# A change to a kernel

A Trainium2 kernel in raw Bass. Each change is traced through the code before it is run; then its result is given, and at the end why.

## The inputs

From the reference program:

~~~python
kernel_name = 'mk_xattn_seq_d2_seqx_r4_9b0c7c'
~~~

The reference program's inputs, by name, type and shape:

~~~text
x: float32 [16, 256, 256]
ctx_1024: float32 [16, 77, 256]
mask_BxS_ff1: float32 [16, 256]
L0_xattn_sa_wq: float32 [256, 256]
L0_xattn_sa_wk: float32 [256, 256]
L0_xattn_sa_wv: float32 [256, 256]
L0_xattn_sa_wo: float32 [256, 256]
L0_xattn_ca_wq: float32 [256, 256]
L0_xattn_ca_wk: float32 [256, 256]
L0_xattn_ca_wv: float32 [256, 256]
L0_xattn_ca_wo: float32 [256, 256]
L0_xattn_ff_w1: float32 [1024, 256]
L0_xattn_ff_b1: float32 [1024]
L0_xattn_ff_w2: float32 [256, 1024]
L0_xattn_ff_b2: float32 [256]
L0_xattn_ln1_g: float32 [256]
L0_xattn_ln1_b: float32 [256]
L0_xattn_ln2_g: float32 [256]
L0_xattn_ln2_b: float32 [256]
L0_xattn_ln3_g: float32 [256]
L0_xattn_ln3_b: float32 [256]
L1_xattn_Wq: float32 [256, 256]
L1_xattn_bq: float32 [256]
L1_xattn_Wk: float32 [256, 256]
L1_xattn_bk: float32 [256]
L1_xattn_Wv: float32 [256, 256]
L1_xattn_bv: float32 [256]
L1_xattn_Wg: float32 [512, 256]
L1_xattn_bg: float32 [256]
~~~

## The kernel

This version passes the check below. Parts that the changes do not touch are left out, as marked.

~~~python
from contextlib import ExitStack
import concourse.bass as bass
from concourse import mybir
F32 = mybir.dt.float32
F32R = mybir.dt.float32r
BF16 = mybir.dt.bfloat16
I32 = mybir.dt.int32
ACT = mybir.ActivationFunctionType
ALU = mybir.AluOpType
AX = mybir.AxisListType
P = 128
B = 16
S = 256
SC = 77
D = 256
H = 16
DH = D // H
F = 1024
KT = D // P
QT = S // P
NT = B * QT
FT = F // P
CT = B * SC
G = 4
SCALE = 1.0 / 16.0
MASK = -1e10
EPS = 1e-6
TINY = 1e-30
ROOT_BITS, ROOT_SLOPE, ROOT_SHIFT = float(0x5F1FFFF9), -0.703952253, 2.38924456 * 0.703952253
TERMS = [(0, 0), (0, 1), (0, 2), (1, 0), (1, 1), (2, 0)]
NTERM = len(TERMS)
KS = NTERM * DH
CB = 6
CCH = [(c * SC, min(CB, B - c) * SC) for c in range(0, B, CB)]
SCE = SC + 1
def f32(ap):
    return ap.bitcast(F32)
def atleast(eng, s, v):
    if not (isinstance(v, int) and v <= 0):
        eng.wait_ge(s, v)
class Sems:
# ... lines 42 to 49 left out
    def __call__(self, name):
        self.n += 1
        self.held.append(self.nc.alloc_semaphore(f"{name}_{self.n}"))
        return self.held[-1]
def mm3(pe, out, a, b, kts, start=True, stop=True):
    last = None
    seq = [(kt, x, y) for kt in kts for x, y in ((0, 0), (1, 0), (0, 1))]
    for n, (kt, x, y) in enumerate(seq):
        last = pe.matmul(out, a(x, kt), b(y, kt), start=start and n == 0, stop=stop and n == len(seq) - 1)
    return last
# ... lines 60 to 63 left out
        def _(pool):
            nc.gpsimd.memset(t.ident[:], 0.0).then_inc(zeroed, 1)
            nc.gpsimd.memset(t.identb[:], 0.0).then_inc(zeroed, 1)
            nc.gpsimd.memset(t.maskb[:], 0.0).then_inc(zeroed, 1)
            pool.wait_ge(zeroed, 3)
            for m in (t.ident, t.identb):
                nc.gpsimd.affine_select(out=m[:], in_=m[:], compare_op=ALU.not_equal, fill=1.0, base=0,
                                        pattern=[[-1, P]], channel_multiplier=1).then_inc(made, 1)
            nc.gpsimd.affine_select(out=t.maskb[:], in_=t.maskb[:], compare_op=ALU.is_ge, fill=MASK, base=0,
                                    pattern=[[0, G], [-1, P]], channel_multiplier=1).then_inc(made, 1)
def context_products(nc, ctx, sem, t, a, sw, d):
    sb = lambda n, s, ty: ctx.enter_context(nc.sbuf_tensor("x_" + n, s, ty))
    ps = lambda n: ctx.enter_context(nc.psum_tensor("x_" + n, [P, 512], F32))
    A = lambda n: a["L0_xattn_" + n]
    NC = len(CCH)
    NTOK = (CT + P - 1) // P
# ... lines 80 to 90 left out
    wqg = sb("wqg", [P, 2, KT, D], F32R)
    parts = sb("parts", [P, 3, B, KT, SC], BF16)
    rest = [sb(f"rest{i}", [P, 512], F32) for i in range(2)]
    fold = sb("fold", [P, B, 2, KT, SCE], F32R)
    vs = [sb(f"vs{i}", [P, H, 2 * DH], F32) for i in range(2)]
    vv = [sb(f"vv{i}", [P, 2, 2 * D], F32R) for i in range(2)]
    colv = sb("colv", [P, 4], F32)
    bgr, bvr = sb("bgr", [1, D], F32), sb("bvr", [1, D], F32)
    rowf, row = sb("rowf", [1, 2 * D], F32), sb("row", [1, 2, 2 * D], F32R)
    cb0 = sb("cb0", [1, 1], F32)
    cbf, cb = sb("cbf", [1, CT], F32), sb("cb", [1, B, 2, SCE], F32R)
    kps, tps, fps = [ps(f"k{i}") for i in range(2)], [ps(f"t{i}") for i in range(2)], [ps(f"f{i}") for i in range(2)]
    vps, vec = ps("v"), ps("vec")
    w_loaded = {n: sem("xw_" + n) for n in raw}
    small, c_loaded = sem("x_small"), [sem("x_ctx") for _ in range(NC)]
    names = ("pads", "ones", "ch", "cl", "wh", "wl", "k", "kp1", "kr", "kp2", "kp3", "wkq", "wkqh", "wkql", "a", "ah", "al", "w2", "w2h", "w2l", "wqg",
             "wqgh", "wqgl", "vec", "colv", "rowa", "rowb", "rowh", "rowl", "cb", "cbf", "cbh", "cbl", "vv", "vvh", "vvl", "vs", "vsc")
    (s_pads, s_ones, s_ch, s_cl, s_wh, s_wl, s_k, s_kp1, s_kr, s_kp2, s_kp3, s_wkq, s_wkqh, s_wkql, s_a, s_ah, s_al, s_w2, s_w2h, s_w2l, s_wqg,
     s_wqgh, s_wqgl, s_vec, s_colv, s_rowa, s_rowb, s_rowh, s_rowl, s_cb, s_cbf, s_cbh, s_cbl, s_vv, s_vvh, s_vvl, s_vs,
     s_vsc) = (sem("x_" + n) for n in names)
    k_stored, a_stored, g_stored, row_stored, cb_stored = (sem("x_stored_" + n) for n in ("k", "a", "g", "row", "cb"))
    vv_stored, vs_stored = [sem("x_vv_stored") for _ in range(2)], [sem("x_v_stored") for _ in range(2)]
# ... lines 113 to 116 left out
    two = lambda v: v[:].rearrange("p (k s) -> p k s", k=KT)
    byb = lambda v, c0, cn: v[:, c0:c0 + cn].rearrange("p (b s) -> p b s", s=SC)
    with nc.Block() as block:
        @block.sync
        def _(sp):
            src = a["ctxT"].rearrange("(k p) c -> p k c", p=P)
            for i, (c0, cn) in enumerate(CCH):
                sp.dma_start(cf[:, :, c0:c0 + cn], src[:, :, c0:c0 + cn]).then_inc(c_loaded[i], 16)
            for n, w in (("cwv", A("ca_wv")), ("wv", a["L1_xattn_Wv"]), ("wg1", a["L1_xattn_Wg"][0:D, :]), ("swq", A("sa_wq")),
                         ("swk", A("sa_wk")), ("swv", A("sa_wv")), ("swo", A("sa_wo"))):
                sp.dma_start(raw[n], lay(w)).then_inc(w_loaded[n], 16)
            for i in range(2):
                sp.dma_start(t.x[i][:], a["xT"][i].rearrange("(k p) s -> p k s", p=P)).then_inc(t.x_loaded[i], 16)
            for n, v in t.rows.items():
                sp.dma_start(v[:], A(n).partition_broadcast(P)).then_inc(small, 16)
            for n, v in t.cols.items():
                sp.dma_start(v[:], a[n + "_col"]).then_inc(small, 16)
            sp.dma_start(t.mask[:], a["maskT"]).then_inc(small, 16)
            for i in range(NTOK):
                r = rows_of(i)
                sp.wait_ge(s_vvl, i + 1)
                sp.dma_start(d.vv[i * P:i * P + r], f32(vv[i % 2][0:r].rearrange("p x c -> p (x c)"))).then_inc(vv_stored[i % 2], 16)
                sp.wait_ge(s_vsc, i + 1)
                sp.dma_start(d.vc[i * P:i * P + r], vs[i % 2][0:r].rearrange("p h c -> p (h c)")).then_inc(vs_stored[i % 2], 16)
            sp.wait_ge(s_wqgl, 1)
            sp.dma_start(d.wqg, f32(wqg[:].rearrange("p x k c -> p (x k c)"))).then_inc(g_stored, 16)
            sp.wait_ge(s_rowl, 1)
            sp.dma_start(d.row, f32(row[:].rearrange("o x c -> o (x c)"))).then_inc(row_stored, 16)
            sp.wait_ge(s_cbl, NC)
            sp.dma_start(d.cb, f32(cb[:].rearrange("o b x s -> o (b x s)"))).then_inc(cb_stored, 16)
            for v in t.x_loaded:
                sp.wait_ge(v, 16)
            for v in (k_stored, a_stored, g_stored, row_stored, cb_stored):
                sp.wait_ge(v, 16)
            for i in range(2):
                sp.wait_ge(vv_stored[i], 16 * (NTOK // 2))
                sp.wait_ge(vs_stored[i], 16 * (NTOK // 2))
            sp.wait_ge(small, 16 * (len(t.rows) + len(t.cols) + 1 + 2))
# ... lines 155 to 217 left out
        def _(act):
            for n, w in (("wkT", a["WkT"]), ("wqT", a["WqT"]), ("cwk", A("ca_wk")), ("wvT", a["WvT"]), ("wg2", a["L1_xattn_Wg"][D:2 * D, :])):
                act.dma_start(raw[n], lay(w)).then_inc(w_loaded[n], 16)
            act.dma_start(bgr[:], a["L1_xattn_bg"].unsqueeze(0)).then_inc(small, 16)
            act.dma_start(bvr[:], a["L1_xattn_bv"].unsqueeze(0)).then_inc(small, 16)
            def weight_high(i):
                n, hi, lo, s = split[i]
                act.wait_ge(w_loaded[n], 16)
                nc.scalar.activation(hi, raw[n], ACT.Copy, scale=s).then_inc(s_wh, 1)
            weight_high(0)
            for c, (c0, cn) in enumerate(CCH):
                act.wait_ge(c_loaded[c], 16)
                nc.scalar.activation(ch[:, :, c0:c0 + cn], cf[:, :, c0:c0 + cn], ACT.Copy).then_inc(s_ch, 1)
            for n in range(KT * NC):
                ot, c = divmod(n, NC)
                c0, cn = CCH[c]
                act.wait_ge(s_k, n + 1)
                nc.scalar.activation(parts[:, 0, c0 // SC:(c0 + cn) // SC, ot, :], byb(kps[n % 2], 0, cn), ACT.Copy).then_inc(s_kp1, 1)
                act.wait_ge(s_kr, n + 1)
                nc.scalar.activation(parts[:, 1, c0 // SC:(c0 + cn) // SC, ot, :], byb(rest[n % 2], 0, cn), ACT.Copy).then_inc(s_kp2, 1)
            act.wait_ge(s_wkq, 1)
            nc.scalar.activation(wkq[0][:], two(fps[0]), ACT.Copy, scale=SCALE).then_inc(s_wkqh, 1)
            act.wait_ge(s_w2, 1)
            nc.scalar.activation(wvv[0][:, :, D:2 * D], two(fps[1]), ACT.Copy).then_inc(s_w2h, 1)
            weight_high(1)
            weight_high(2)
            act.wait_ge(s_colv, 1)
            for n in range(KT * NC):
                ot, c = divmod(n, NC)
                c0, cn = CCH[c]
                act.wait_ge(s_a, n + 1)
                nc.scalar.activation(fold[:, c0 // SC:(c0 + cn) // SC, 0, ot, 0:SC], byb(kps[n % 2], 0, cn), ACT.Identity,
                                     bias=colv[:, ot:ot + 1]).then_inc(s_ah, 1)
            act.wait_ge(s_kp3, KT * NC)
            act.dma_start(d.kc.rearrange("p t b x -> p (t b x)"), parts[:].rearrange("p t b k s -> p (t b k s)")).then_inc(k_stored, 16)
            for c, (c0, cn) in enumerate(CCH):
                act.wait_ge(s_cbf, c + 1)
                nc.scalar.activation(cb[:, c0 // SC:(c0 + cn) // SC, 0, 0:SC], byb(cbf, c0, cn), ACT.Copy).then_inc(s_cbh, 1)
            act.wait_ge(s_rowb, 1)
            nc.scalar.activation(row[:, 0, :], rowf[:], ACT.Copy).then_inc(s_rowh, 1)
            act.wait_ge(s_wqg, 1)
            nc.scalar.activation(wqg[:, 0, :, :], two(fps[0]), ACT.Copy).then_inc(s_wqgh, 1)
            for i in range(NTOK):
                r = rows_of(i)
                act.wait_ge(s_vv, i + 1)
                atleast(act, vv_stored[i % 2], 16 * (i // 2))
                nc.scalar.activation(vv[i % 2][0:r, 0, :], tps[i % 2][0:r, :], ACT.Copy).then_inc(s_vvh, 1)
                if 3 + i < len(split):
                    weight_high(3 + i)
                if i == 1:
                    act.wait_ge(s_al, KT * NC)
                    act.wait_ge(s_pads, 2)
                    act.dma_start(d.fold.rearrange("p b x -> p (b x)"), f32(fold[:].rearrange("p b x k s -> p (b x k s)"))).then_inc(a_stored, 16)
        @block.vector
        def _(dve):
# ... lines 273 to 299 left out
            for n in range(KT * NC):
# ... lines 301 to 303 left out
                nc.vector.scalar_tensor_tensor(fold[:, c0 // SC:(c0 + cn) // SC, 1, ot, 0:SC], byb(kps[n % 2], 0, cn), colv[:, ot:ot + 1],
                                               f32(fold[:, c0 // SC:(c0 + cn) // SC, 0, ot, 0:SC]), ALU.add, ALU.subtract).then_inc(s_al, 1)
            for c, (c0, cn) in enumerate(CCH):
                dve.wait_ge(s_cb, c + 1)
                nc.vector.tensor_scalar(cbf[:, c0:c0 + cn], kps[c % 2][0:1, 0:cn], cb0[:], SCALE, ALU.add, ALU.mult).then_inc(s_cbf, 1)
            for c, (c0, cn) in enumerate(CCH):
                dve.wait_ge(s_cbh, c + 1)
                nc.vector.tensor_tensor(cb[:, c0 // SC:(c0 + cn) // SC, 1, 0:SC], byb(cbf, c0, cn), f32(cb[:, c0 // SC:(c0 + cn) // SC, 0, 0:SC]),
                                        ALU.subtract).then_inc(s_cbl, 1)
            dve.wait_ge(s_rowh, 1)
            nc.vector.tensor_tensor(row[:, 1, :], rowf[:], f32(row[:, 0, :]), ALU.subtract).then_inc(s_rowl, 1)
            dve.wait_ge(s_wqgh, 1)
            nc.vector.tensor_tensor(wqg[:, 1, :, :], two(fps[0]), f32(wqg[:, 0, :, :]), ALU.subtract).then_inc(s_wqgl, 1)
            dve.wait_ge(s_ones, 2)
            for i in range(NTOK):
# ... lines 319 to 327 left out
        def _(pool):
            for v in vs:
                nc.gpsimd.memset(v[:, :, DH:2 * DH], 1.0).then_inc(s_ones, 1)
            nc.gpsimd.memset(f32(fold[:, :, :, :, SC:SCE]), 0.0).then_inc(s_pads, 1)
            nc.gpsimd.memset(f32(cb[:, :, :, SC:SCE]), 0.0).then_inc(s_pads, 1)
            for n in range(KT * NC):
                ot, c = divmod(n, NC)
                c0, cn = CCH[c]
                pool.wait_ge(s_kp2, n + 1)
                nc.gpsimd.tensor_tensor(parts[:, 2, c0 // SC:(c0 + cn) // SC, ot, :], byb(rest[n % 2], 0, cn),
                                        parts[:, 1, c0 // SC:(c0 + cn) // SC, ot, :], ALU.subtract).then_inc(s_kp3, 1)
def cross_feed_forward(nc, ctx, sem, t, b1, b2, ln1, ln2, q_dram, d, w1_dram, w2_dram):
    sb = lambda n, s, d: ctx.enter_context(nc.sbuf_tensor("c_" + n, s, d))
    ps = lambda n: ctx.enter_context(nc.psum_tensor("c_" + n, [P, 512], F32))
    KX = KS + 2
    U, US = 8, 6
    NSTK, NPT, NHID = 3, 4, 3
    ST_LAG, AV_LAG, UP_LAG = 11, 13, 44
    groups = [range(0, 6), range(6, 11), range(11, 16)]
    z1, z2 = sb("z1", [P, QT, D], F32), sb("z2", [P, QT, D], F32)
    xh, xl = sb("xh", [P, KT, S], F32R), sb("xl", [P, KT, S], F32R)
# ... lines 349 to 358 left out
    on = sb("on", [P, 8, 2, DH], F32)
# ... lines 360 to 387 left out
    real = lambda b: 0 <= b < B
    two = lambda v: v[:].rearrange("p (k s) -> p k s", k=KT)
    with nc.Block() as block:
        @block.sync
        def _(sp):
            def store_parts(c):
                sp.wait_ge(s_p3, c + 1)
                sp.dma_start(q_dram[c].rearrange("t (p x) -> p t x", p=P),
                             parts[c % 2][:].rearrange("p t k s -> p t (k s)")).then_inc(stored[c % 2], 16)
            def load_keys(c):
                atleast(sp, s_st, U * (c - NSTK + 1))
                row = 0
                for n in (3, 2, 1):
                    for term in range(n):
                        sp.dma_start(sk[c % NSTK][row + term:row + n * DH:n].rearrange("r h s -> r (h s)"),
                                     d.kc[:, term, c].rearrange("(d e) x -> d e x", d=DH)).then_inc(stacked[c % NSTK], 16)
                    row += n * DH
            def load_values(c):
                atleast(sp, s_av, 4 * (c - NSTK + 1))
                sp.dma_start(vc[c % NSTK][:].rearrange("p h c -> p (h c)"), d.vc[c * SC:(c + 1) * SC]).then_inc(stacked[c % NSTK], 16)
            def load_queries(c):
                sp.wait_ge(stored[c % 2], 16 * (c // 2 + 1))
                src = q_dram[c].rearrange("t (d x) -> t d x", d=DH)
                row = 0
                for term, n in ((0, 3), (1, 2), (2, 1)):
                    sp.dma_start(sq[c % NSTK][row:row + n * DH].rearrange("r h s -> r (h s)"),
                                 src[term].unsqueeze(1).broadcast_to([DH, n, H * S])).then_inc(stacked[c % NSTK], 16)
                    row += n * DH
            for c in range(NSTK):
                load_keys(c)
                load_values(c)
            for c in range(B):
                store_parts(c)
                if c >= NSTK:
                    load_keys(c)
                    load_values(c)
                load_queries(c)
                if c in (1, 3):
                    w, src = ((raw_w1, w1_dram), (raw_w2, w2_dram))[c // 2]
                    sp.dma_start(w[:], src.rearrange("(k p) c -> p k c", p=P)).then_inc(loaded[c // 2], 16)
# ... lines 428 to 462 left out
            def scores(c, u):
                if not real(c) or u >= US:
                    return
                qt, heads = u // 3, groups[u % 3]
                n = US * c + u
                if u == 0:
                    pe.wait_ge(stacked[c % NSTK], 16 * 10 * (c // NSTK + 1))
                atleast(pe, s_max, n)
                for i, h in enumerate(heads):
                    last = mt(s_ps[:, i * SC:(i + 1) * SC], sq[c % NSTK][0:KS, h, qt * P:(qt + 1) * P],
                              sk[c % NSTK][0:KS, h, :], start=True, stop=True, skip_group_check=True)
                last.then_inc(s_s, 1)
# ... lines 475 to 605 left out
            def exps(g):
                if not real(g // U):
                    return
                act.wait_ge(s_st, g + 1)
                atleast(act, s_av, (g - NPT) // 2 + 1)
                nc.scalar.activation(pT[g % NPT][:], st_ps[0:SC, :], ACT.Exp).then_inc(s_exp, 1)
# ... lines 612 to 617 left out
            def weight_high(i):
                src, w, (hi, lo), k = pieces[i]
                act.wait_ge(loaded[w], 16)
                nc.scalar.activation(hi[:, k, :], src[:, k, :], ACT.Copy).then_inc(s_wh, 1)
# ... lines 622 to 695 left out
            def maxes(c, u):
                if not real(c) or u >= US:
                    return
                qt, heads = u // 3, groups[u % 3]
                dve.wait_ge(s_s, US * c + u + 1)
                if u == 0:
                    atleast(dve, s_mt, c - 1)
                nc.vector.tensor_reduce(nm[c % 2][:, QT * heads[0] + qt:QT * heads[-1] + qt + 1:QT],
                                        s_ps[:, 0:len(heads) * SC].rearrange("p (h k) -> p h k", k=SC),
                                        AX.X, ALU.max, negate=True).then_inc(s_max, 1)
# ... lines 706 to 915 left out
def self_attention(nc, ctx, sem, t, wq, wk, wv, wo, x_dram, xT_dram, qk_dram):
    sb = lambda n, s, d: ctx.enter_context(nc.sbuf_tensor("a_" + n, s, d))
    ps = lambda n, c: ctx.enter_context(nc.psum_tensor("a_" + n, [P, c], F32))
    KX = KS + 2
    PAIR_OF_ONES = 1.0 + 0x3F80 / 2.0 ** 23
    U = 12
    NU = U * B
    NSTK, NPT, NVP = 4, 6, 4
    ST_LAG, EXP_LAG, SEL_LAG, AV_LAG = 20, 21, 22, 25
    x = t.x
    xh = [sb(f"xh{i}", [P, KT, S], F32R) for i in range(2)]
    xl = [sb(f"xl{i}", [P, KT, S], F32R) for i in range(2)]
# ... lines 928 to 937 left out
    on = [sb(f"on{i}", [P, 8, 2, DH], F32) for i in range(2)]
# ... lines 939 to 958 left out
    real = lambda b: 0 <= b < B
# ... lines 960 to 970 left out
        def _(sp):
            def load_x(c):
                atleast(sp, s_xl, c - 1)
                sp.dma_start(x[c % 2][:], xT_dram[c].rearrange("(k p) s -> p k s", p=P)).then_inc(x_loaded[c % 2], 16)
            def store_parts(c):
                sp.wait_ge(s_p3, c + 1)
                sp.dma_start(qk_dram[c].rearrange("w t (p x) -> p (w t) x", p=P),
                             parts[c % 2][:].rearrange("p w t k s -> p (w t) (k s)")).then_inc(stored[c % 2], 16)
            def load_stacks(c):
                sp.wait_ge(stored[c % 2], 16 * (c // 2 + 1))
                atleast(sp, s_st, U * (c - NSTK + 1))
                q, k, done = sq[c % NSTK], sk[c % NSTK], stacked[c % NSTK]
                src = qk_dram[c].rearrange("w t (d x) -> w t d x", d=DH)
                row = 0
                for term, n in ((0, 3), (1, 2), (2, 1)):
                    sp.dma_start(q[row:row + n * DH].rearrange("r h s -> r (h s)"),
                                 src[0, term].unsqueeze(1).broadcast_to([DH, n, H * S])).then_inc(done, 16)
                    sp.dma_start(k[row:row + n * DH].rearrange("r h s -> r (h s)"),
                                 src[1, 0:n].rearrange("t d x -> d t x")).then_inc(done, 16)
                    row += n * DH
            for n in range(-2, B):
                if real(n + 4):
                    load_x(n + 4)
                if real(n + 2):
                    store_parts(n + 2)
                    load_stacks(n + 2)
                    if n == 4:
                        for w, src in t.next_weights:
                            sp.dma_start(w[:], src).then_inc(raw_loaded, 16)
                    sp.dma_start(t.res[:, QT * (n + 2):QT * (n + 2) + QT, :], x_dram[n + 2]).then_inc(res_loaded[n % 2], 16)
# ... lines 1001 to 1003 left out
            def scores(g):
                c, u = divmod(g, U)
                if not real(c):
                    return
                qt, heads, w = score_unit(u)
                if u == 0:
                    pe.wait_ge(stacked[c % NSTK], 16 * 6 * (c // NSTK + 1))
                atleast(pe, s_max, g - 1)
                out = s_ps[g % 2]
                diag = out[:].rearrange("p (h k) -> p h k", h=len(heads))[:, :, w - P:w]
                mt(diag, t.identb[:], t.maskb[:, 0:len(heads), :], start=True, stop=False, skip_group_check=True)
                for i, h in enumerate(heads):
                    last = mt(out[:, i * w:(i + 1) * w], sq[c % NSTK][0:KS, h, qt * P:(qt + 1) * P], sk[c % NSTK][0:KS, h, 0:w],
                              start=False, stop=True, skip_group_check=True)
                last.then_inc(s_s, 1)
# ... lines 1019 to 1139 left out
            def exps(g):
                if not real(g // U):
                    return
                act.wait_ge(s_st, g + 1)
                atleast(act, s_av, (g - NPT) // 3 + 1)
                nc.scalar.activation(pT[g % NPT][:], st_ps[g % 2][:], ACT.Exp).then_inc(s_exp, 1)
# ... lines 1146 to 1174 left out
            def maxes(g):
                c, u = divmod(g, U)
                if not real(c):
                    return
                qt, heads, w = score_unit(u)
                dve.wait_ge(s_s, g + 1)
                if u == 0:
                    atleast(dve, s_mt, c - 1)
                nc.vector.tensor_reduce(nm[c % 2][:, QT * heads[0] + qt:QT * heads[-1] + qt + 1:QT],
                                        s_ps[g % 2][:].rearrange("p (h k) -> p h k", h=len(heads)),
                                        AX.X, ALU.max, negate=True).then_inc(s_max, 1)
# ... lines 1186 to 1324 left out
def gated_attention(nc, ctx, sem, t, d, ln, out):
    sb = lambda n, s, ty: ctx.enter_context(nc.sbuf_tensor("g_" + n, s, ty))
    gamma, beta = ln
    ps = lambda n, c: ctx.enter_context(nc.psum_tensor("g_" + n, [P, c], F32))
    ND = 3
    xh = [sb(f"xh{i}", [P, KT, S], F32R) for i in range(3)]
    xl = [sb(f"xl{i}", [P, KT, S], F32R) for i in range(3)]
    fold = [sb(f"fold{i}", [P, 2, KT, SCE], F32R) for i in range(ND)]
    vv = [sb(f"vv{i}", [SCE, 2, 2 * D], F32R) for i in range(ND)]
    cb = sb("cb", [1, B, 2, SCE], F32R)
    wqg = sb("wqg", [P, 2, KT, D], F32R)
    onef, one = sb("onef", [1, P], F32), sb("one", [1, P], F32R)
    z = [sb(f"z{i}", [P, QT, D], F32) for i in range(2)]
    nmr = sb("nmr", [P, NT], F32)
    half_mask = sb("half_mask", [P, NT], F32)
    p_sb = [sb(f"p{i}", [P, QT, SCE], F32) for i in range(2)]
    nmax, sums, rec = sb("nmax", [P, QT], F32), sb("sums", [P, QT], F32), sb("rec", [P, QT], F32)
    pth, ptl = sb("pth", [SCE, QT, P], F32R), sb("ptl", [SCE, QT, P], F32R)
    gate = [sb(f"gate{i}", [P, QT, D], F32) for i in range(2)]
    gated = [sb(f"gated{i}", [P, QT, D], F32) for i in range(2)]
    fin = [sb(f"fin{i}", [P, QT, D], F32) for i in range(2)]
    ht = [ps(f"ht{i}", 512) for i in range(2)]
    sc, pt = ps("sc", 512), ps("pt", 512)
    xo = [ps(f"xo{i}", QT * 2 * D) for i in range(2)]
    names = ("nmr", "half", "onef", "one", "pad", "z", "zg", "h", "ht", "xh", "xl", "sc", "max", "exp", "rec", "p", "pt", "pth", "ptl", "gates", "xo", "fact", "gated", "fin")
    (s_nmr, s_half, s_onef, s_one, s_pad, s_z, s_zg, s_h, s_ht, s_xh, s_xl, s_sc, s_max, s_exp, s_rec, s_p, s_pt, s_pth, s_ptl, s_gates, s_xo, s_fact, s_gated, s_fin) = (sem("g_" + n) for n in names)
    w_loaded, row_loaded = sem("g_weights"), sem("g_row")
    f_loaded, v_loaded = [sem("g_fold") for _ in range(ND)], [sem("g_values") for _ in range(ND)]
    stored = [sem("out_stored") for _ in range(2)]
    steps = range(-3, B + 3)
    real = lambda b: 0 <= b < B
    two = lambda v: v[:].rearrange("p (k s) -> p k s", k=KT)
    with nc.Block() as block:
        @block.sync
        def _(sp):
            def load(c):
                atleast(sp, s_sc, c - ND + 1)
                sp.dma_start(f32(fold[c % ND][:].rearrange("p x k s -> p (x k s)")), d.fold[:, c]).then_inc(f_loaded[c % ND], 16)
                atleast(sp, s_xo, c - ND + 1)
                sp.dma_start(f32(vv[c % ND][0:SC].rearrange("p x c -> p (x c)")), d.vv[c * SC:(c + 1) * SC]).then_inc(v_loaded[c % ND], 16)
            def store(c):
                sp.wait_ge(s_fin, c + 1)
                sp.dma_start(out[c], fin[c % 2][:]).then_inc(stored[c % 2], 16)
            for c in range(ND):
                load(c)
            for c in range(B):
                if c + ND < B:
                    load(c + ND)
                store(c)
            for i in range(2):
                sp.wait_ge(stored[i], 16 * (B // 2))
        @block.tensor
        def _(pe):
            mt = nc.tensor.matmul
            def turn_h(c):
                if not real(c):
                    return
                pe.wait_ge(s_h, c + 1)
                atleast(pe, s_xl, c - 1)
                for kt in range(KT):
                    for qt in range(QT):
                        last = nc.tensor.transpose(ht[c % 2][:, kt * S + qt * P:kt * S + (qt + 1) * P],
                                                   t.res[:, QT * c + qt, kt * P:(kt + 1) * P], t.ident[:])
                last.then_inc(s_ht, 1)
            def scores(c):
                if not real(c):
                    return
                if c == 0:
                    pe.wait_ge(w_loaded, 16 * 2)
                    pe.wait_ge(s_one, 1)
                pe.wait_ge(s_xl, c + 1)
                pe.wait_ge(f_loaded[c % ND], 16 * (c // ND + 1))
                atleast(pe, s_exp, c)
                for qt in range(QT):
                    o = sc[:, qt * SCE:(qt + 1) * SCE]
                    mm3(nc.tensor, o, lambda x, kt: (xh, xl)[x][c % 3][:, kt, qt * P:(qt + 1) * P], lambda y, kt: fold[c % ND][:, y, kt, :], range(KT),
                        stop=False)
                    mt(o, one[:], cb[:, c, 0, :], start=False, stop=False)
                    last = mt(o, one[:], cb[:, c, 1, :], start=False, stop=True)
                last.then_inc(s_sc, 1)
            def turn_p(c):
                if not real(c):
                    return
                pe.wait_ge(s_p, c + 1)
                atleast(pe, s_ptl, c)
                for qt in range(QT):
                    last = nc.tensor.transpose(pt[0:SCE, qt * P:(qt + 1) * P], p_sb[c % 2][:, qt, :], t.ident[:])
                last.then_inc(s_pt, 1)
            def gates(c):
                if not real(c):
                    return
                atleast(pe, s_gated, c - 1)
                for qt in range(QT):
                    last = mm3(nc.tensor, xo[c % 2][:, qt * 2 * D + D:(qt + 1) * 2 * D], lambda x, kt: (xh, xl)[x][c % 3][:, kt, qt * P:(qt + 1) * P],
                               lambda y, kt: wqg[:, y, kt, :], range(KT))
                last.then_inc(s_gates, 1)
            def mix(c):
                if not real(c):
                    return
                if c == 0:
                    pe.wait_ge(row_loaded, 16 * ND)
                pe.wait_ge(s_ptl, c + 1)
                pe.wait_ge(v_loaded[c % ND], 16 * (c // ND + 1))
                for qt in range(QT):
                    for i, (x, y) in enumerate(((0, 0), (1, 0), (0, 1))):
                        last = mt(xo[c % 2][:, qt * 2 * D:(qt + 1) * 2 * D], (pth, ptl)[x][:, qt, :], vv[c % ND][:, y, :], start=False, stop=i == 2,
                                  skip_group_check=True)
                last.then_inc(s_xo, 1)
            for n in steps:
                mix(n - 2)
                scores(n)
                turn_p(n - 1)
                turn_h(n + 1)
                gates(n - 1)
        @block.scalar
        def _(act):
            act.dma_start(f32(wqg[:].rearrange("p x k c -> p (x k c)")), d.wqg).then_inc(w_loaded, 16)
            act.dma_start(f32(cb[:].rearrange("o b x s -> o (b x s)")), d.cb).then_inc(w_loaded, 16)
            for v in vv:
                act.dma_start(f32(v[SC:SCE].rearrange("p x c -> p (x c)")), d.row).then_inc(row_loaded, 16)
            def normed(c):
                if not real(c):
                    return
                atleast(act, s_zg, c - 1)
                for qt in range(QT):
                    n = QT * c + qt
                    last = nc.scalar.activation(z[c % 2][:, qt, :], t.res[:, n, :], ACT.Identity, scale=t.rstd[:, n:n + 1], bias=nmr[:, n:n + 1])
                last.then_inc(s_z, 1)
            def x_high(c):
                if not real(c):
                    return
                act.wait_ge(s_ht, c + 1)
                atleast(act, s_gates, c - 2)
                nc.scalar.activation(xh[c % 3][:], two(ht[c % 2]), ACT.Copy).then_inc(s_xh, 1)
            def exps(c):
                if not real(c):
                    return
                act.wait_ge(s_max, c + 1)
                atleast(act, s_pt, c - 1)
                for qt in range(QT):
                    last = nc.scalar.activation(p_sb[c % 2][:, qt, 0:SC], sc[:, qt * SCE:qt * SCE + SC], ACT.Exp, bias=nmax[:, qt:qt + 1],
                                                accum_out=sums[:, qt:qt + 1])
                last.then_inc(s_exp, 1)
            def p_high(c):
                if not real(c):
                    return
                act.wait_ge(s_pt, c + 1)
                atleast(act, s_xo, c)
                nc.scalar.activation(pth[:], pt[0:SCE, 0:S].rearrange("p (q s) -> p q s", q=QT), ACT.Copy).then_inc(s_pth, 1)
            def gate_tanh(c):
                if not real(c):
                    return
                act.wait_ge(s_xo, c + 1)
                atleast(act, s_gated, c - 1)
                nc.scalar.activation(gate[c % 2][:], xo[c % 2][:].rearrange("p (q c) -> p q c", q=QT)[:, :, D:2 * D], ACT.Tanh, scale=0.5).then_inc(s_fact, 1)
            act.wait_ge(s_nmr, 1)
            act.wait_ge(s_onef, 1)
            nc.scalar.activation(one[:], onef[:], ACT.Copy).then_inc(s_one, 1)
            for n in steps:
                gate_tanh(n - 2)
                exps(n)
                p_high(n - 1)
                x_high(n + 1)
                normed(n + 3)
        @block.vector
        def _(dve):
            def maxes(c):
                if not real(c):
                    return
                dve.wait_ge(s_sc, c + 1)
                nc.vector.tensor_reduce(nmax[:], sc[:, 0:QT * SCE].rearrange("p (q k) -> p q k", q=QT)[:, :, 0:SC], AX.X, ALU.max,
                                        negate=True).then_inc(s_max, 1)
            def shares(c):
                if not real(c):
                    return
                dve.wait_ge(s_exp, c + 1)
                nc.vector.reciprocal(rec[:], sums[:]).then_inc(s_rec, 1)
                dve.wait_ge(s_rec, c + 1)
                nc.vector.tensor_tensor(p_sb[c % 2][:, :, 0:SC], p_sb[c % 2][:, :, 0:SC], rec[:].unsqueeze(2).broadcast_to([P, QT, SC]),
                                        ALU.mult).then_inc(s_p, 1)
            def x_low(c):
                if not real(c):
                    return
                dve.wait_ge(s_xh, c + 1)
                nc.vector.tensor_tensor(xl[c % 3][:], two(ht[c % 2]), f32(xh[c % 3][:]), ALU.subtract).then_inc(s_xl, 1)
            def p_low(c):
                if not real(c):
                    return
                dve.wait_ge(s_pth, c + 1)
                nc.vector.tensor_tensor(ptl[:], pt[0:SCE, 0:S].rearrange("p (q s) -> p q s", q=QT), f32(pth[:]), ALU.subtract).then_inc(s_ptl, 1)
            def gate_x(c):
                if not real(c):
                    return
                dve.wait_ge(s_fact, c + 1)
                atleast(dve, s_fin, c - 1)
                nc.vector.scalar_tensor_tensor(gated[c % 2][:], gate[c % 2][:], 1.0, xo[c % 2][:].rearrange("p (q c) -> p q c", q=QT)[:, :, 0:D],
                                               ALU.add, ALU.mult).then_inc(s_gated, 1)
            def finish(c):
                if not real(c):
                    return
                dve.wait_ge(s_gated, c + 1)
                dve.wait_ge(s_h, c + 1)
                atleast(dve, stored[c % 2], 16 * (c // 2))
                for qt in range(QT):
                    n = QT * c + qt
                    last = nc.vector.scalar_tensor_tensor(fin[c % 2][:, qt, :], gated[c % 2][:, qt, :], half_mask[:, n:n + 1], t.res[:, n, :],
                                                          ALU.mult, ALU.add)
                last.then_inc(s_fin, 1)
            nc.vector.scalar_tensor_tensor(nmr[:], t.mv[:, :, 0], -1.0, t.rstd[:], ALU.mult, ALU.mult).then_inc(s_nmr, 1)
            nc.vector.memset(onef[:], 1.0).then_inc(s_onef, 1)
            for v in p_sb:
                nc.vector.memset(v[:, :, SC:SCE], 1.0).then_inc(s_pad, 1)
            nc.vector.tensor_scalar(half_mask[:], t.mask[:], 0.5, None, ALU.mult).then_inc(s_half, 1)
            dve.wait_ge(s_half, 1)
            for n in steps:
                maxes(n)
                gate_x(n - 2)
                shares(n)
                p_low(n - 1)
                x_low(n + 1)
                finish(n - 2)
        @block.gpsimd
        def _(pool):
            def scaled(c):
                if not real(c):
                    return
                pool.wait_ge(s_z, c + 1)
                nc.gpsimd.tensor_tensor(z[c % 2][:], z[c % 2][:], gamma.unsqueeze(1).broadcast_to([P, QT, D]), ALU.mult).then_inc(s_zg, 1)
                pool.wait_ge(s_zg, c + 1)
                nc.gpsimd.tensor_tensor(t.res[:, QT * c:QT * c + QT, :], z[c % 2][:], beta.unsqueeze(1).broadcast_to([P, QT, D]), ALU.add).then_inc(s_h, 1)
            for n in steps:
                scaled(n + 2)
class Tensors:
    pass
def program(nc, a, out):
    with ExitStack() as whole:
        sem = Sems(nc)
        run = sem.stage
        def sb(name, shape, dt, ctx=whole):
            return ctx.enter_context(nc.sbuf_tensor(name, shape, dt))
# ... lines 1565 to 1573 left out
        qk_dram = nc.dram_tensor("qk_parts", (B, 2, 3, DH * H * S), BF16).ap()
        q_dram = nc.dram_tensor("q_parts", (B, 3, DH * H * S), BF16).ap()
        d.kc = nc.dram_tensor("kc_parts", (P, 3, B, KT * SC), BF16).ap()
        d.vc = nc.dram_tensor("vc_rows", (CT, H * 2 * DH), F32).ap()
        d.fold = nc.dram_tensor("fold_rows", (P, B, 2 * KT * SCE), F32).ap()
        d.vv = nc.dram_tensor("vv_rows", (CT, 4 * D), F32).ap()
        d.wqg = nc.dram_tensor("wqg_parts", (P, 2 * KT * D), F32).ap()
        d.row = nc.dram_tensor("bias_row", (1, 4 * D), F32).ap()
        d.cb = nc.dram_tensor("key_bias", (1, B * 2 * SCE), F32).ap()
        A = lambda n: a["L0_xattn_" + n]
        with ExitStack() as mid:
            t.next_split = [[sb(f"{n}{i}", [P, KT, D], F32R, mid) for i in range(2)] for n in ("ca_wq", "ca_wo")]
            t.next_scale = (SCALE, 1.0)
            with ExitStack() as ctx:
# ... lines 1588 to 1591 left out
                t.x_loaded = [whole.enter_context(nc.semaphore(f"x_first_{i}")) for i in range(2)]
# ... lines 1593 to 1602 left out
def kernel(**inputs):
# ... lines 1604 to 1625 left out
    for n, v in laid.items():
        arrays["in_" + n] = v
        aps[n] = nc.dram_tensor("in_" + n, v.shape, mybir.dt.from_np(v.dtype), kind="ExternalInput").ap()
    out = nc.dram_tensor("out", (B, S, D), F32, kind="ExternalOutput").ap()
# ... lines 1630 to 1632 left out
~~~

## The check

Each version is built for the chip and then run in the instruction-level simulator with its race detector on. The run must end, and the outputs must be finite and agree with the reference within bounds. A version can fail by a data race, a semaphore race, a deadlock, NaN or inf, wrong values, a read of memory that it has not written, or a refusal by the build. The simulator fills memory that was never written with NaN and refuses most reads of bytes that still belong to an earlier tile. The race detector takes semaphore waits and drains, with what follows from them, as order. Queue order serves between TensorE's matmuls and transposes, except in the row-tile case below; on another engine it does not order a compute instruction's write after an earlier compute instruction's read, whatever the distance. It also counts as data races, when nothing orders them, two engines on one PSUM bank and 32-partition quadrant, reads included; two matmuls from different row tiles of one tiling mode into one bank and quadrant; and two Pool instructions in which different Q7 cores both read or both write the same 16 partitions, the cores being counted from each operand's start partition. A wait on an engine's compute instruction covers its earlier compute instructions. Most reads of SBUF or PSUM bytes last written under another tensor's name are refused, padding included.

## Change 1, to the kernel above

~~~diff
--- before.py
+++ after.py
@@ -98,15 +98,15 @@
     bgr, bvr = sb("bgr", [1, D], F32), sb("bvr", [1, D], F32)
     rowf, row = sb("rowf", [1, 2 * D], F32), sb("row", [1, 2, 2 * D], F32R)
     cb0 = sb("cb0", [1, 1], F32)
-    cbf, cb = sb("cbf", [1, CT], F32), sb("cb", [1, B, 2, SCE], F32R)
+    cbf = sb("cbf", [1, CT], F32)
     kps, tps, fps = [ps(f"k{i}") for i in range(2)], [ps(f"t{i}") for i in range(2)], [ps(f"f{i}") for i in range(2)]
     vps, vec = ps("v"), ps("vec")
     w_loaded = {n: sem("xw_" + n) for n in raw}
     small, c_loaded = sem("x_small"), [sem("x_ctx") for _ in range(NC)]
     names = ("pads", "ones", "ch", "cl", "wh", "wl", "k", "kp1", "kr", "kp2", "kp3", "wkq", "wkqh", "wkql", "a", "ah", "al", "w2", "w2h", "w2l", "wqg",
-             "wqgh", "wqgl", "vec", "colv", "rowa", "rowb", "rowh", "rowl", "cb", "cbf", "cbh", "cbl", "vv", "vvh", "vvl", "vs", "vsc")
+             "wqgh", "wqgl", "vec", "colv", "rowa", "rowb", "rowh", "rowl", "cb", "cbf", "vv", "vvh", "vvl", "vs", "vsc")
     (s_pads, s_ones, s_ch, s_cl, s_wh, s_wl, s_k, s_kp1, s_kr, s_kp2, s_kp3, s_wkq, s_wkqh, s_wkql, s_a, s_ah, s_al, s_w2, s_w2h, s_w2l, s_wqg,
-     s_wqgh, s_wqgl, s_vec, s_colv, s_rowa, s_rowb, s_rowh, s_rowl, s_cb, s_cbf, s_cbh, s_cbl, s_vv, s_vvh, s_vvl, s_vs,
+     s_wqgh, s_wqgl, s_vec, s_colv, s_rowa, s_rowb, s_rowh, s_rowl, s_cb, s_cbf, s_vv, s_vvh, s_vvl, s_vs,
      s_vsc) = (sem("x_" + n) for n in names)
     k_stored, a_stored, g_stored, row_stored, cb_stored = (sem("x_stored_" + n) for n in ("k", "a", "g", "row", "cb"))
     vv_stored, vs_stored = [sem("x_vv_stored") for _ in range(2)], [sem("x_v_stored") for _ in range(2)]
@@ -142,8 +142,8 @@
             sp.dma_start(d.wqg, f32(wqg[:].rearrange("p x k c -> p (x k c)"))).then_inc(g_stored, 16)
             sp.wait_ge(s_rowl, 1)
             sp.dma_start(d.row, f32(row[:].rearrange("o x c -> o (x c)"))).then_inc(row_stored, 16)
-            sp.wait_ge(s_cbl, NC)
-            sp.dma_start(d.cb, f32(cb[:].rearrange("o b x s -> o (b x s)"))).then_inc(cb_stored, 16)
+            sp.wait_ge(s_cbf, NC)
+            sp.dma_start(d.cb, cbf[:]).then_inc(cb_stored, 16)
             for v in t.x_loaded:
                 sp.wait_ge(v, 16)
             for v in (k_stored, a_stored, g_stored, row_stored, cb_stored):
@@ -250,9 +250,6 @@
                                      bias=colv[:, ot:ot + 1]).then_inc(s_ah, 1)
             act.wait_ge(s_kp3, KT * NC)
             act.dma_start(d.kc.rearrange("p t b x -> p (t b x)"), parts[:].rearrange("p t b k s -> p (t b k s)")).then_inc(k_stored, 16)
-            for c, (c0, cn) in enumerate(CCH):
-                act.wait_ge(s_cbf, c + 1)
-                nc.scalar.activation(cb[:, c0 // SC:(c0 + cn) // SC, 0, 0:SC], byb(cbf, c0, cn), ACT.Copy).then_inc(s_cbh, 1)
             act.wait_ge(s_rowb, 1)
             nc.scalar.activation(row[:, 0, :], rowf[:], ACT.Copy).then_inc(s_rowh, 1)
             act.wait_ge(s_wqg, 1)
@@ -266,7 +263,7 @@
                     weight_high(3 + i)
                 if i == 1:
                     act.wait_ge(s_al, KT * NC)
-                    act.wait_ge(s_pads, 2)
+                    act.wait_ge(s_pads, 1)
                     act.dma_start(d.fold.rearrange("p b x -> p (b x)"), f32(fold[:].rearrange("p b x k s -> p (b x k s)"))).then_inc(a_stored, 16)
         @block.vector
         def _(dve):
@@ -306,10 +303,6 @@
             for c, (c0, cn) in enumerate(CCH):
                 dve.wait_ge(s_cb, c + 1)
                 nc.vector.tensor_scalar(cbf[:, c0:c0 + cn], kps[c % 2][0:1, 0:cn], cb0[:], SCALE, ALU.add, ALU.mult).then_inc(s_cbf, 1)
-            for c, (c0, cn) in enumerate(CCH):
-                dve.wait_ge(s_cbh, c + 1)
-                nc.vector.tensor_tensor(cb[:, c0 // SC:(c0 + cn) // SC, 1, 0:SC], byb(cbf, c0, cn), f32(cb[:, c0 // SC:(c0 + cn) // SC, 0, 0:SC]),
-                                        ALU.subtract).then_inc(s_cbl, 1)
             dve.wait_ge(s_rowh, 1)
             nc.vector.tensor_tensor(row[:, 1, :], rowf[:], f32(row[:, 0, :]), ALU.subtract).then_inc(s_rowl, 1)
             dve.wait_ge(s_wqgh, 1)
@@ -329,7 +322,6 @@
             for v in vs:
                 nc.gpsimd.memset(v[:, :, DH:2 * DH], 1.0).then_inc(s_ones, 1)
             nc.gpsimd.memset(f32(fold[:, :, :, :, SC:SCE]), 0.0).then_inc(s_pads, 1)
-            nc.gpsimd.memset(f32(cb[:, :, :, SC:SCE]), 0.0).then_inc(s_pads, 1)
             for n in range(KT * NC):
                 ot, c = divmod(n, NC)
                 c0, cn = CCH[c]
@@ -1329,11 +1321,11 @@
     ND = 3
     xh = [sb(f"xh{i}", [P, KT, S], F32R) for i in range(3)]
     xl = [sb(f"xl{i}", [P, KT, S], F32R) for i in range(3)]
-    fold = [sb(f"fold{i}", [P, 2, KT, SCE], F32R) for i in range(ND)]
+    GS = D + SCE
+    wf = [sb(f"wf{i}", [P, 2, KT, GS], F32R) for i in range(ND)]
     vv = [sb(f"vv{i}", [SCE, 2, 2 * D], F32R) for i in range(ND)]
-    cb = sb("cb", [1, B, 2, SCE], F32R)
-    wqg = sb("wqg", [P, 2, KT, D], F32R)
-    onef, one = sb("onef", [1, P], F32), sb("one", [1, P], F32R)
+    cb = sb("cb", [P, B, SC], F32)
+    s_sb = sb("s_sb", [P, QT, SC], F32)
     z = [sb(f"z{i}", [P, QT, D], F32) for i in range(2)]
     nmr = sb("nmr", [P, NT], F32)
     half_mask = sb("half_mask", [P, NT], F32)
@@ -1343,23 +1335,24 @@
     gate = [sb(f"gate{i}", [P, QT, D], F32) for i in range(2)]
     gated = [sb(f"gated{i}", [P, QT, D], F32) for i in range(2)]
     fin = [sb(f"fin{i}", [P, QT, D], F32) for i in range(2)]
-    ht = [ps(f"ht{i}", 512) for i in range(2)]
-    sc, pt = ps("sc", 512), ps("pt", 512)
-    xo = [ps(f"xo{i}", QT * 2 * D) for i in range(2)]
-    names = ("nmr", "half", "onef", "one", "pad", "z", "zg", "h", "ht", "xh", "xl", "sc", "max", "exp", "rec", "p", "pt", "pth", "ptl", "gates", "xo", "fact", "gated", "fin")
-    (s_nmr, s_half, s_onef, s_one, s_pad, s_z, s_zg, s_h, s_ht, s_xh, s_xl, s_sc, s_max, s_exp, s_rec, s_p, s_pt, s_pth, s_ptl, s_gates, s_xo, s_fact, s_gated, s_fin) = (sem("g_" + n) for n in names)
-    w_loaded, row_loaded = sem("g_weights"), sem("g_row")
+    ht, pt = ps("ht", 512), ps("pt", 512)
+    gs = [ps(f"gs{i}", QT * 512) for i in range(2)]
+    xo = [ps(f"xo{i}", 512) for i in range(2)]
+    names = ("nmr", "half", "pad", "z", "zg", "h", "ht", "xh", "xl", "gs", "biased", "max", "exp", "rec", "p", "pt", "pth", "ptl", "xo", "fact", "gated", "fin")
+    (s_nmr, s_half, s_pad, s_z, s_zg, s_h, s_ht, s_xh, s_xl, s_gs, s_biased, s_max, s_exp, s_rec, s_p, s_pt, s_pth, s_ptl, s_xo, s_fact, s_gated, s_fin) = (sem("g_" + n) for n in names)
+    w_loaded, b_loaded, row_loaded = [sem("g_weights") for _ in range(ND)], sem("g_key_bias"), sem("g_row")
     f_loaded, v_loaded = [sem("g_fold") for _ in range(ND)], [sem("g_values") for _ in range(ND)]
     stored = [sem("out_stored") for _ in range(2)]
     steps = range(-3, B + 3)
     real = lambda b: 0 <= b < B
     two = lambda v: v[:].rearrange("p (k s) -> p k s", k=KT)
+    halves = lambda v: v[:].rearrange("p (q c) -> p q c", q=QT)
     with nc.Block() as block:
         @block.sync
         def _(sp):
             def load(c):
-                atleast(sp, s_sc, c - ND + 1)
-                sp.dma_start(f32(fold[c % ND][:].rearrange("p x k s -> p (x k s)")), d.fold[:, c]).then_inc(f_loaded[c % ND], 16)
+                atleast(sp, s_gs, c - ND + 1)
+                sp.dma_start(f32(wf[c % ND][:, :, :, D:GS]), d.fold[:, c].rearrange("p (x k s) -> p x k s", x=2, k=KT)).then_inc(f_loaded[c % ND], 16)
                 atleast(sp, s_xo, c - ND + 1)
                 sp.dma_start(f32(vv[c % ND][0:SC].rearrange("p x c -> p (x c)")), d.vv[c * SC:(c + 1) * SC]).then_inc(v_loaded[c % ND], 16)
             def store(c):
@@ -1380,28 +1373,24 @@
                 if not real(c):
                     return
                 pe.wait_ge(s_h, c + 1)
-                atleast(pe, s_xl, c - 1)
+                atleast(pe, s_xl, c)
                 for kt in range(KT):
                     for qt in range(QT):
-                        last = nc.tensor.transpose(ht[c % 2][:, kt * S + qt * P:kt * S + (qt + 1) * P],
+                        last = nc.tensor.transpose(ht[:, kt * S + qt * P:kt * S + (qt + 1) * P],
                                                    t.res[:, QT * c + qt, kt * P:(kt + 1) * P], t.ident[:])
                 last.then_inc(s_ht, 1)
-            def scores(c):
-                if not real(c):
-                    return
-                if c == 0:
-                    pe.wait_ge(w_loaded, 16 * 2)
-                    pe.wait_ge(s_one, 1)
+            def gates_and_scores(c):
+                if not real(c):
+                    return
+                if c < ND:
+                    pe.wait_ge(w_loaded[c], 16)
                 pe.wait_ge(s_xl, c + 1)
                 pe.wait_ge(f_loaded[c % ND], 16 * (c // ND + 1))
-                atleast(pe, s_exp, c)
+                atleast(pe, s_fact, c - 1)
                 for qt in range(QT):
-                    o = sc[:, qt * SCE:(qt + 1) * SCE]
-                    mm3(nc.tensor, o, lambda x, kt: (xh, xl)[x][c % 3][:, kt, qt * P:(qt + 1) * P], lambda y, kt: fold[c % ND][:, y, kt, :], range(KT),
-                        stop=False)
-                    mt(o, one[:], cb[:, c, 0, :], start=False, stop=False)
-                    last = mt(o, one[:], cb[:, c, 1, :], start=False, stop=True)
-                last.then_inc(s_sc, 1)
+                    last = mm3(nc.tensor, halves(gs[c % 2])[:, qt, 0:GS], lambda x, kt: (xh, xl)[x][c % 3][:, kt, qt * P:(qt + 1) * P],
+                               lambda y, kt: wf[c % ND][:, y, kt, :], range(KT))
+                last.then_inc(s_gs, 1)
             def turn_p(c):
                 if not real(c):
                     return
@@ -1410,14 +1399,6 @@
                 for qt in range(QT):
                     last = nc.tensor.transpose(pt[0:SCE, qt * P:(qt + 1) * P], p_sb[c % 2][:, qt, :], t.ident[:])
                 last.then_inc(s_pt, 1)
-            def gates(c):
-                if not real(c):
-                    return
-                atleast(pe, s_gated, c - 1)
-                for qt in range(QT):
-                    last = mm3(nc.tensor, xo[c % 2][:, qt * 2 * D + D:(qt + 1) * 2 * D], lambda x, kt: (xh, xl)[x][c % 3][:, kt, qt * P:(qt + 1) * P],
-                               lambda y, kt: wqg[:, y, kt, :], range(KT))
-                last.then_inc(s_gates, 1)
             def mix(c):
                 if not real(c):
                     return
@@ -1425,21 +1406,26 @@
                     pe.wait_ge(row_loaded, 16 * ND)
                 pe.wait_ge(s_ptl, c + 1)
                 pe.wait_ge(v_loaded[c % ND], 16 * (c // ND + 1))
+                atleast(pe, s_gated, c - 1)
                 for qt in range(QT):
-                    for i, (x, y) in enumerate(((0, 0), (1, 0), (0, 1))):
-                        last = mt(xo[c % 2][:, qt * 2 * D:(qt + 1) * 2 * D], (pth, ptl)[x][:, qt, :], vv[c % ND][:, y, :], start=False, stop=i == 2,
+                    shares = ((0, 0), (1, 0), (0, 1))
+                    for i, (x, y) in enumerate(shares):
+                        mt(xo[c % 2][:, qt * D:(qt + 1) * D], (pth, ptl)[x][:, qt, :], vv[c % ND][:, y, 0:D], start=i == 0, stop=i == 2,
+                           skip_group_check=True)
+                    for i, (x, y) in enumerate(shares):
+                        last = mt(halves(gs[c % 2])[:, qt, 0:D], (pth, ptl)[x][:, qt, :], vv[c % ND][:, y, D:2 * D], start=False, stop=i == 2,
                                   skip_group_check=True)
                 last.then_inc(s_xo, 1)
             for n in steps:
                 mix(n - 2)
-                scores(n)
+                gates_and_scores(n)
                 turn_p(n - 1)
                 turn_h(n + 1)
-                gates(n - 1)
         @block.scalar
         def _(act):
-            act.dma_start(f32(wqg[:].rearrange("p x k c -> p (x k c)")), d.wqg).then_inc(w_loaded, 16)
-            act.dma_start(f32(cb[:].rearrange("o b x s -> o (b x s)")), d.cb).then_inc(w_loaded, 16)
+            for v, done in zip(wf, w_loaded):
+                act.dma_start(f32(v[:, :, :, 0:D]), d.wqg.rearrange("p (x k c) -> p x k c", x=2, k=KT)).then_inc(done, 16)
+            act.dma_start(cb[:].rearrange("p b s -> p (b s)"), d.cb[0].partition_broadcast(P)).then_inc(b_loaded, 16)
             for v in vv:
                 act.dma_start(f32(v[SC:SCE].rearrange("p x c -> p (x c)")), d.row).then_inc(row_loaded, 16)
             def normed(c):
@@ -1454,15 +1440,15 @@
                 if not real(c):
                     return
                 act.wait_ge(s_ht, c + 1)
-                atleast(act, s_gates, c - 2)
-                nc.scalar.activation(xh[c % 3][:], two(ht[c % 2]), ACT.Copy).then_inc(s_xh, 1)
+                atleast(act, s_gs, c - 2)
+                nc.scalar.activation(xh[c % 3][:], two(ht), ACT.Copy).then_inc(s_xh, 1)
             def exps(c):
                 if not real(c):
                     return
                 act.wait_ge(s_max, c + 1)
                 atleast(act, s_pt, c - 1)
                 for qt in range(QT):
-                    last = nc.scalar.activation(p_sb[c % 2][:, qt, 0:SC], sc[:, qt * SCE:qt * SCE + SC], ACT.Exp, bias=nmax[:, qt:qt + 1],
+                    last = nc.scalar.activation(p_sb[c % 2][:, qt, 0:SC], s_sb[:, qt, :], ACT.Exp, bias=nmax[:, qt:qt + 1],
                                                 accum_out=sums[:, qt:qt + 1])
                 last.then_inc(s_exp, 1)
             def p_high(c):
@@ -1476,10 +1462,8 @@
                     return
                 act.wait_ge(s_xo, c + 1)
                 atleast(act, s_gated, c - 1)
-                nc.scalar.activation(gate[c % 2][:], xo[c % 2][:].rearrange("p (q c) -> p q c", q=QT)[:, :, D:2 * D], ACT.Tanh, scale=0.5).then_inc(s_fact, 1)
+                nc.scalar.activation(gate[c % 2][:], halves(gs[c % 2])[:, :, 0:D], ACT.Tanh, scale=0.5).then_inc(s_fact, 1)
             act.wait_ge(s_nmr, 1)
-            act.wait_ge(s_onef, 1)
-            nc.scalar.activation(one[:], onef[:], ACT.Copy).then_inc(s_one, 1)
             for n in steps:
                 gate_tanh(n - 2)
                 exps(n)
@@ -1491,9 +1475,14 @@
             def maxes(c):
                 if not real(c):
                     return
-                dve.wait_ge(s_sc, c + 1)
-                nc.vector.tensor_reduce(nmax[:], sc[:, 0:QT * SCE].rearrange("p (q k) -> p q k", q=QT)[:, :, 0:SC], AX.X, ALU.max,
-                                        negate=True).then_inc(s_max, 1)
+                if c == 0:
+                    dve.wait_ge(b_loaded, 16)
+                dve.wait_ge(s_gs, c + 1)
+                atleast(dve, s_exp, c)
+                nc.vector.tensor_tensor(s_sb[:], halves(gs[c % 2])[:, :, D:D + SC], cb[:, c, :].unsqueeze(1).broadcast_to([P, QT, SC]),
+                                        ALU.add).then_inc(s_biased, 1)
+                dve.wait_ge(s_biased, c + 1)
+                nc.vector.tensor_reduce(nmax[:], s_sb[:], AX.X, ALU.max, negate=True).then_inc(s_max, 1)
             def shares(c):
                 if not real(c):
                     return
@@ -1506,7 +1495,7 @@
                 if not real(c):
                     return
                 dve.wait_ge(s_xh, c + 1)
-                nc.vector.tensor_tensor(xl[c % 3][:], two(ht[c % 2]), f32(xh[c % 3][:]), ALU.subtract).then_inc(s_xl, 1)
+                nc.vector.tensor_tensor(xl[c % 3][:], two(ht), f32(xh[c % 3][:]), ALU.subtract).then_inc(s_xl, 1)
             def p_low(c):
                 if not real(c):
                     return
@@ -1517,7 +1506,7 @@
                     return
                 dve.wait_ge(s_fact, c + 1)
                 atleast(dve, s_fin, c - 1)
-                nc.vector.scalar_tensor_tensor(gated[c % 2][:], gate[c % 2][:], 1.0, xo[c % 2][:].rearrange("p (q c) -> p q c", q=QT)[:, :, 0:D],
+                nc.vector.scalar_tensor_tensor(gated[c % 2][:], gate[c % 2][:], 1.0, halves(xo[c % 2]),
                                                ALU.add, ALU.mult).then_inc(s_gated, 1)
             def finish(c):
                 if not real(c):
@@ -1531,7 +1520,6 @@
                                                           ALU.mult, ALU.add)
                 last.then_inc(s_fin, 1)
             nc.vector.scalar_tensor_tensor(nmr[:], t.mv[:, :, 0], -1.0, t.rstd[:], ALU.mult, ALU.mult).then_inc(s_nmr, 1)
-            nc.vector.memset(onef[:], 1.0).then_inc(s_onef, 1)
             for v in p_sb:
                 nc.vector.memset(v[:, :, SC:SCE], 1.0).then_inc(s_pad, 1)
             nc.vector.tensor_scalar(half_mask[:], t.mask[:], 0.5, None, ALU.mult).then_inc(s_half, 1)
@@ -1579,7 +1567,7 @@
         d.vv = nc.dram_tensor("vv_rows", (CT, 4 * D), F32).ap()
         d.wqg = nc.dram_tensor("wqg_parts", (P, 2 * KT * D), F32).ap()
         d.row = nc.dram_tensor("bias_row", (1, 4 * D), F32).ap()
-        d.cb = nc.dram_tensor("key_bias", (1, B * 2 * SCE), F32).ap()
+        d.cb = nc.dram_tensor("key_bias", (1, CT), F32).ap()
         A = lambda n: a["L0_xattn_" + n]
         with ExitStack() as mid:
             t.next_split = [[sb(f"{n}{i}", [P, KT, D], F32R, mid) for i in range(2)] for n in ("ca_wq", "ca_wo")]
~~~

### Trace

1. Hunks in order.
- context_products: `cb`, `s_cbh`, `s_cbl` and the high/low split of `cb` go; `d.cb` is stored from `cbf` after `s_cbf >= NC`; the `cb` pad memset goes and the `s_pads` wait drops to 1.
- gated_attention buffers: `wf[3]` of [P,2,KT,334] replace `fold` and `wqg`; `cb` is [P,B,SC] F32; `s_sb` is new; PSUM holds `ht`, `pt`, `gs[2]`, `xo[2]`.
- SP `load`: the fold goes into `wf[..., D:GS]` behind `s_gs`.
- PE: `turn_h` uses one `ht`; `gates_and_scores` replaces `scores` and `gates`; `mix` writes `xo` and accumulates into `gs`.
- ACT: new loads; `x_high`, `exps`, `gate_tanh` read other buffers; `one` goes.
- DVE: `maxes` adds `cb` into `s_sb`; `x_low`, `gate_x` change operands.
- `d.cb` becomes (1, CT).

2. context_products. `cbf` is [1,1232]; CCH covers 462+462+308 = 1232 columns, each written by the `tensor_scalar` that increments `s_cbf`. `sp.wait_ge(s_cbf, NC)` covers all three. `s_pads` now has one increment, the `fold` pad memset, and `act.wait_ge(s_pads, 1)` matches it. The removed ACT block held `act.wait_ge(s_cbf, c + 1)`; after it ACT reads `fps[0]` and `tps`, while DVE's `cbf` instructions read `kps`, other banks. The removed DVE block held only `s_cbh`. Do PE writes depend on those? The PE body and part of the DVE body are left out; no guess is made.

3. PSUM space. 1 + 1 + 2×2 + 2×1 = 8 banks, as before (2+1+1+4). `halves(gs)[:, qt, 0:GS]` starts at column qt×512, 334 wide, inside one bank. GS is even. SBUF: `wf` is 3×2×2×334×4 = 16032 bytes, `cb` 4928, `s_sb` 616; removed are 3744 + 9984 + 4096 + 1024 = 18848. Growth is about 2.7 KiB; the total cannot be formed.

4. Who writes `wf`? ACT loads columns 0:256 of every slot (`w_loaded[i]`, waited at `c < ND`); SP loads columns 256:334 including the zero pad, waited by `f_loaded`. The byte ranges are disjoint. The reload for c=3 waits `s_gs >= 1`, the end of gates_and_scores(0), the last reader of slot 0; c=15 waits 13, batch 12, slot 0. `cb` is written by the broadcast DMA and `dve.wait_ge(b_loaded, 16)` precedes the first read.

5. Accumulation bits. The Trainium skill, page "PSUM — Partial Sum Buffer", states that a starting matmul clears the written bits of its whole bank, not the data. For `gs`: each qt has its own bank, `mm3` starts once and sets bits on 0:334; `mix` adds with `start=False` on 0:256, where the bits are set, and no other start touches that bank before gates_and_scores(c+2), issued after mix(c) in the same step. For `xo`: qt=0 runs its three matmuls on 0:256, then qt=1 starts on 256:512 and clears the bits; qt=0 is complete and its data stays. The `gs` matmuls between go to another bank. Values: the old `xo` columns 0:D took p·vv[0:D], columns D:2D took gates plus p·vv[D:2D]; the new split gives the same sums.

6. `gs[c % 2]` across engines. Order for c: PE write (`s_gs`), DVE read in `maxes`, PE accumulate in `mix`, ACT read in `gate_tanh`, PE rewrite for c+2.
- DVE read after the write: `dve.wait_ge(s_gs, c + 1)`.
- Is mix(c) ordered after the DVE read? It waits `s_ptl >= c + 1`; p_low(c) is issued on DVE at step c+1, after maxes(c) at step c, and a wait on an engine's compute instruction covers its earlier compute instructions.
- ACT read: `act.wait_ge(s_xo, c + 1)`, which follows the same chain, so DVE and ACT are not on the bank together.
- Rewrite: `atleast(pe, s_fact, c - 1)`: c=2 waits 1 (tanh of 0), c=9 waits 8 (tanh of 7), c=15 waits 14 (tanh of 13).
Meanwhile maxes(c+1) reads the other pair of banks.

7. `xo[c % 2]`. mix(c) waits `s_gated >= c - 1`: c=2 waits for gate_x(0), the only reader of `xo[0]`. gate_x(c) waits `s_fact >= c + 1`, and tanh(c) waited `s_xo >= c + 1`. Shapes: `halves(xo)` is [P,2,256], as `gated`; it is the single PSUM input.

8. Single `ht`. turn_h(c) waits `s_xl >= c`: c=1 waits x_low(0), which itself waited `s_xh >= 1`, so both readers of batch 0 are done; c=15 waits 15. x_high(c) waits `s_ht`, x_low(c) waits `s_xh`; ACT and DVE read in turn.

9. `xh`, `xl` slots. x_high(c) waits `s_gs >= c - 2`: c=3 waits 1, gates_and_scores(0), now the only reader of slot 0. x_low(3) inherits this through `s_xh >= 4`.

10. `s_sb`, `nmax`, `sums`. The add for c waits `s_exp >= c`, exps(c−1), the ACT reader of `s_sb` and `nmax`. Is the add ordered after DVE's own reduce of c−1, a read of `s_sb`? exps(c−1) waited `s_max >= c`, so the wait carries it. The reduce waits `s_biased`. exps(c) waits `s_max >= c + 1`. exps(c) rewrites `sums`, read by `reciprocal` in shares(c−1), which precedes maxes(c) on DVE and is covered by `s_max`. `rec` is rewritten in shares(c) after `s_exp >= c + 1`, which follows maxes(c) and so shares(c−1). The add takes one PSUM and one SBUF input, both from partition 0, shape [P,2,77]; the pad column 333 is not read. The bias enters as full fp32, no coarser than the former high plus low.

11. Removed waits. `s_onef`, `s_one` guarded `one` only. `act.wait_ge(s_nmr, 1)` stays. The pad memsets of `p_sb` are covered by `s_p`. `atleast(pe, s_exp, c)` guarded `sc`, which is gone.

12. Deadlock, step n=5. PE mix(3) needs `s_ptl >= 4` (DVE step 4), `s_gated >= 2` (DVE step 3). ACT tanh(3) needs mix(3). PE gates_and_scores(5) needs `s_fact >= 4`, tanh(3), first in ACT's step 5, and `s_xl >= 6` (DVE step 4). DVE maxes(5) needs that and exps(4). exps(5) needs maxes(5) and `s_pt >= 4`. turn_p(4) needs shares(4), step 4. turn_h(6) needs `s_xl >= 6` and `s_h >= 7`; scaled(6) needs normed(6), ACT step 3. SP runs load(c+3) behind `s_xo >= c + 1`, then store(c): the fold for 5 is issued after store(1) and needs `s_gs >= 3`; finish(1) is DVE step 3. The values for 5 need mix(2), step 4, and are used at step 7. finish(3) needs `stored[1] >= 16`, store(1), issued after load(4), which needs mix(1). No cycle. At c=0 all `atleast` values are ≤ 0; at the end `s_fin` reaches 16 and each `stored` 128.

13. Semaphore counts. `w_loaded[i]` and `b_loaded` each take one DMA and a wait for 16; `row_loaded` waits for the full 48. Each `f_loaded` slot has one DMA in flight, held back by `s_gs`.

14. Forecast. No fault was found in the printed lines. The riskiest new access is the `start=False` accumulation of `mix` into `gs` after DVE has read that bank, closed by `pe.wait_ge(s_ptl, c + 1)`, with the rewrite closed by `atleast(pe, s_fact, c - 1)`. The remaining risk lies in the left-out lines of context_products and in SBUF space. The version is expected to pass.

Verdict before the run: it passes the check (chance of passing: 80 in 100).

### Result

The version passed the check. It also gave the right result on a Trainium2 chip.

## Why change 1 passed

A near version failed with a semaphore race:

~~~text
SemaphoreRace: PE (I-14539) waits for semaphore $124 g_weights_193 >= 16, which can be met by Activation (I-15172) (incremented it to 16) and also by Activation (I-15174) (incremented it to 48): on hardware the wait may pass after either.
~~~

From that version to this one:

~~~diff
--- before.py
+++ after.py
@@ -1341,5 +1341,5 @@
     names = ("nmr", "half", "pad", "z", "zg", "h", "ht", "xh", "xl", "gs", "biased", "max", "exp", "rec", "p", "pt", "pth", "ptl", "xo", "fact", "gated", "fin")
     (s_nmr, s_half, s_pad, s_z, s_zg, s_h, s_ht, s_xh, s_xl, s_gs, s_biased, s_max, s_exp, s_rec, s_p, s_pt, s_pth, s_ptl, s_xo, s_fact, s_gated, s_fin) = (sem("g_" + n) for n in names)
-    w_loaded, b_loaded, row_loaded = sem("g_weights"), sem("g_key_bias"), sem("g_row")
+    w_loaded, b_loaded, row_loaded = [sem("g_weights") for _ in range(ND)], sem("g_key_bias"), sem("g_row")
     f_loaded, v_loaded = [sem("g_fold") for _ in range(ND)], [sem("g_values") for _ in range(ND)]
     stored = [sem("out_stored") for _ in range(2)]
@@ -1384,5 +1384,5 @@
                     return
                 if c < ND:
-                    pe.wait_ge(w_loaded, 16 * (c + 1))
+                    pe.wait_ge(w_loaded[c], 16)
                 pe.wait_ge(s_xl, c + 1)
                 pe.wait_ge(f_loaded[c % ND], 16 * (c // ND + 1))
@@ -1390,5 +1390,5 @@
                 for qt in range(QT):
                     last = mm3(nc.tensor, halves(gs[c % 2])[:, qt, 0:GS], lambda x, kt: (xh, xl)[x][c % 3][:, kt, qt * P:(qt + 1) * P],
-                               lambda y, kt: wf[c % ND][:, y, kt, :], range(KT), stop=False)
+                               lambda y, kt: wf[c % ND][:, y, kt, :], range(KT))
                 last.then_inc(s_gs, 1)
             def turn_p(c):
@@ -1424,6 +1424,6 @@
         @block.scalar
         def _(act):
-            for v in wf:
-                act.dma_start(f32(v[:, :, :, 0:D]), d.wqg.rearrange("p (x k c) -> p x k c", x=2, k=KT)).then_inc(w_loaded, 16)
+            for v, done in zip(wf, w_loaded):
+                act.dma_start(f32(v[:, :, :, 0:D]), d.wqg.rearrange("p (x k c) -> p x k c", x=2, k=KT)).then_inc(done, 16)
             act.dma_start(cb[:].rearrange("p b s -> p (b s)"), d.cb[0].partition_broadcast(P)).then_inc(b_loaded, 16)
             for v in vv:
~~~

The change loads `d.wqg` three times, once into columns `0:D` of each `wf` slot, by three ACT DMAs with no wait between them. This is the place that could most easily have broken. It holds because `w_loaded` is `[sem("g_weights") for _ in range(ND)]`, each DMA does `.then_inc(done, 16)` on its own semaphore, and `pe.wait_ge(w_loaded[c], 16)` can be met only by the load of slot c.

The near version put all three DMAs on one semaphore and waited `16 * (c + 1)`: 16, 32, 48. The message shows PE's wait for 16 (I-14539, c = 0) being met by I-15172 or by I-15174, likely the first and third loads.

The rule comes from the message and agrees with the Trainium skill, page "DMA: Bandwidth & Descriptors": completion is not FIFO per issuing engine, and a later DMA's increments can fill the count of a shared semaphore before the earlier one has landed. PE could then read `wf[0]` unloaded; that effect on the chip is not run.

The passing kernel also shares `row_loaded` among three DMAs, but `pe.wait_ge(row_loaded, 16 * ND)` asks for the full 48. The old `w_loaded` likewise waited for its full `16 * 2`.

The trace in hindsight. Step 13 decided it: one DMA and one wait for 16 per `w_loaded[i]`, the full 48 for `row_loaded`. Step 14 ranked the accumulation into `gs` as the riskiest access and did not name these semaphores, where the near version broke.

Step 9 is false in "now the only reader of slot 0": `x_low(0)` also reads `xh[0]` through `f32(xh[c % 3][:])`. The order still holds, because gates_and_scores(0) waited `s_xl >= 1` before incrementing `s_gs`.

Step 2 left the omitted PE and DVE lines open, and step 3 could not form the SBUF total. The pass settles both doubts, and the right result on the chip supports step 5.

To carry over. When a change turns one load into several DMAs in flight, one per buffer slot, check that each wait is either on a semaphore of that slot alone or for the full count of all DMAs on the semaphore, save those whose increments are ordered after the wait or after the increments it counts; among DMAs without such order, a partial count such as `16 * (c + 1)` does not name a DMA.
